# Attention block: the high halves of the float32r splits for x, att and qk are produced on the Vector engine instead of the Scalar engine

A Trainium2 kernel in raw Bass, reviewed for correctness before it was run.

## The reference

~~~python
import numpy as np
import jax
import jax.numpy as jnp
def _softmax(x, axis=-1):
    return jax.nn.softmax(x, axis=axis)
def _gelu(x):
    return jax.nn.gelu(x, approximate=True)
def _silu(x):
    return jax.nn.silu(x)
def _sigmoid(x):
    return jax.nn.sigmoid(x)
def _layernorm(x, axis=-1, eps=1e-05):
    m = jnp.mean(x, axis=axis, keepdims=True)
    v = jnp.var(x, axis=axis, keepdims=True)
    return (x - m) / jnp.sqrt(v + eps)
def _scatter_add(tgt, idx, src, axis=0):
    return tgt.at[idx].add(src)
def _segment_sum(src, seg, n):
    return jax.ops.segment_sum(src, seg, n)
kernel_name = 'mk_macaron_d1_jaxref_r4_01f609'
def setup_inputs(seed: int=0):
    np.random.seed(seed)
    _w = jnp.asarray
    def _L0_attn_setup():
        import jax, jax.numpy as jnp
        import numpy as np
        HEAD_NUM = 16
        NEG_BIG = 1000000.0
        key = jax.random.key(seed)
        ks = jax.random.split(key, 5)
        E = 256
        B, S = (1, 1024)
        x = jax.random.normal(ks[0], (B, S, E), dtype=jnp.float32)
        W1 = jax.random.normal(ks[1], (E, 3 * E), dtype=jnp.float32) * (1.0 / np.sqrt(E))
        b1 = jax.random.normal(ks[2], (3 * E,), dtype=jnp.float32) * 0.02
        Wp = jax.random.normal(ks[3], (E, E), dtype=jnp.float32) * (1.0 / np.sqrt(E))
        bp = jax.random.normal(ks[4], (E,), dtype=jnp.float32) * 0.02
        return {'x': x, 'W1': W1, 'b1': b1, 'Wp': Wp, 'bp': bp}
    _L0_attn_in = _L0_attn_setup()
    def _L0_ffn_setup():
        import jax, jax.numpy as jnp
        import numpy as np
        NUM_EXPERTS = 8
        EXPERT_CAPACITY = 2.0
        key = jax.random.key(seed)
        k1, k2, k3, k4 = jax.random.split(key, 4)
        B, T, C, H, E = (4, 1024, 256, 1024, NUM_EXPERTS)
        x = jax.random.normal(k1, (B, T, C), jnp.float32)
        gate_w = jax.random.normal(k2, (C, E), jnp.float32) * 0.02
        w1 = jax.random.normal(k3, (E, C, H), jnp.float32) * 0.02
        w2 = jax.random.normal(k4, (E, H, C), jnp.float32) * 0.02
        return {'x': x, 'gate_w': gate_w, 'w1': w1, 'w2': w2}
    _L0_ffn_in = _L0_ffn_setup()
    _d = {'L0_attn_x': _L0_attn_in['x'], 'L0_attn_W1': _L0_attn_in['W1'], 'L0_attn_b1': _L0_attn_in['b1'], 'L0_attn_Wp': _L0_attn_in['Wp'], 'L0_attn_bp': _L0_attn_in['bp'], 'L0_ffn_gate_w': _L0_ffn_in['gate_w'], 'L0_ffn_w1': _L0_ffn_in['w1'], 'L0_ffn_w2': _L0_ffn_in['w2']}
    _x0 = _d['L0_attn_x']
    _d['L0_attn_x'] = jax.random.normal(jax.random.fold_in(jax.random.key(seed), 1), (4, 1024, 256), dtype=_x0.dtype)
    del _x0
    return _d
def reference(L0_attn_x, L0_attn_W1, L0_attn_b1, L0_attn_Wp, L0_attn_bp, L0_ffn_gate_w, L0_ffn_w1, L0_ffn_w2):
    def _L0_attn_ref(x, W1, b1, Wp, bp):
        import jax, jax.numpy as jnp
        import numpy as np
        HEAD_NUM = 16
        NEG_BIG = 1000000.0
        B, S, E = x.shape
        H = HEAD_NUM
        d = E // H
        dk = jnp.asarray(d, x.dtype) ** 0.5
        h = x @ W1 + b1
        h = jnp.swapaxes(h.reshape(B, S, H, 3 * d), 1, 2)
        q, k, v = (h[..., :d], h[..., d:2 * d], h[..., 2 * d:])
        w = jnp.einsum('bhqd,bhkd->bhqk', q, k) / dk
        mask = jnp.tril(jnp.ones((S, S), dtype=x.dtype))
        w = jax.nn.softmax(w * mask - (1.0 - mask) * NEG_BIG, axis=-1)
        a = jnp.einsum('bhqk,bhkd->bhqd', w, v)
        a = jnp.swapaxes(a, 1, 2).reshape(B, S, E)
        return a @ Wp + bp
    def _L0_ffn_ref(x, gate_w, w1, w2):
        import jax, jax.numpy as jnp
        import numpy as np
        NUM_EXPERTS = 8
        EXPERT_CAPACITY = 2.0
        B, T, C = x.shape
        E = gate_w.shape[1]
        cap = int(EXPERT_CAPACITY * T / E)
        scores = jnp.einsum('BTC,CE->BTE', x, gate_w)
        probs = jax.nn.softmax(scores, axis=-1)
        probs_et = jnp.transpose(probs, (0, 2, 1))
        top_p, top_idx = jax.lax.top_k(probs_et, cap)
        xin = jnp.take_along_axis(x[:, None, :, :], top_idx[..., None], axis=2)
        h = jax.nn.gelu(jnp.einsum('BElC,ECH->BElH', xin, w1), approximate=False)
        y = jnp.einsum('BElH,EHC->BElC', h, w2)
        y = y * top_p[..., None]
        b_idx = jnp.arange(B)[:, None, None]
        out = jnp.zeros((B, T, C), x.dtype).at[b_idx, top_idx].add(y)
        return out
    x = L0_attn_x
    x = x + 0.5 * _L0_ffn_ref(_layernorm(x, axis=-1), L0_ffn_gate_w, L0_ffn_w1, L0_ffn_w2)
    x = x + _L0_attn_ref(_layernorm(x, axis=-1), L0_attn_W1, L0_attn_b1, L0_attn_Wp, L0_attn_bp)
    x = x + 0.5 * _L0_ffn_ref(_layernorm(x, axis=-1), L0_ffn_gate_w, L0_ffn_w1, L0_ffn_w2)
    return x
_drawn_inputs = setup_inputs
def setup_inputs(seed=0):
    import zlib
    import numpy as np
    out = dict(_drawn_inputs(seed))
    spreads = {}
    factors = {'L0_attn_bp': 2.937}
    for name, (base, spread) in spreads.items():
        noise = np.random.default_rng([zlib.crc32(name.encode()), seed]).standard_normal(out[name].shape)
        drawn = base * np.exp(spread * noise) if base else spread * noise
        out[name] = jnp.asarray(drawn.astype(out[name].dtype))
    for name, factor in factors.items():
        out[name] = (out[name] * factor).astype(out[name].dtype)
    return out
~~~

## The kernel before

This version passed the check below.

Parts that the change does not touch are left out, as marked.

~~~python
from contextlib import ExitStack
import concourse.bass as bass
from concourse import mybir
ALU = mybir.AluOpType
ACT = mybir.ActivationFunctionType
AX = mybir.AxisListType
F32 = mybir.dt.float32
F32R = mybir.dt.float32r
BF16 = mybir.dt.bfloat16
F16 = mybir.dt.float16
I32 = mybir.dt.int32
U32 = mybir.dt.uint32
P = 128
PAD = 32
BANK = 512
LN_EPS = 1e-5
DIGITS = 15
TOGETHER = 5
ds = bass.ds
class Shapes:
    def __init__(self, x, gate_w, w1):
        self.B, self.T, self.C = x.shape
# ... lines 23 to 58 left out
class Moments:
    DVE_STEPS = 3
# ... lines 61 to 69 left out
class Gate(Moments):
    DVE_STEPS = Moments.DVE_STEPS + 4
    def __init__(self, s, sb, sem, turn, score, tag, like=None):
        super().__init__(s, sb, sem, tag)
        self.turn, self.score = turn, score
# ... lines 75 to 93 left out
def gate_stats(g, dve, chain, x):
# ... lines 95 to 102 left out
    chain.settle()
    dve.tensor_scalar(g.ve[:], g.mv[:, :, 1], LN_EPS, None, ALU.add).then_inc(g.var_ready, 1)
def gate_rstd(g, pool, b, power):
    pool.wait_ge(g.var_ready, b + 1)
# ... lines 107 to 123 left out
def gate_score(g, pe, gate, wide):
# ... lines 125 to 129 left out
    last.then_inc(g.wide_ready, 1)
def gate_score_copy(g, dve, nth, wide):
    dve.wait_ge(g.wide_ready, nth + 1)
    dve.tensor_copy(g.wide[:], wide).then_inc(g.wide_copied, 1)
def gate_score_turn(g, pe, nth, score, ident):
    pe.wait_ge(g.wide_copied, nth + 1)
    for n in range(2):
        last = pe.transpose(score[:, n * P:(n + 1) * P], g.wide[:, n * P:(n + 1) * P], ident[:])
# ... lines 138 to 148 left out
def gate_softmax_front(g, dve, chain, score):
# ... lines 150 to 153 left out
    return dve.tensor_tensor(g.sub[:].rearrange("p (q n) e -> p q n e", n=2), by_tile(g, score),
                             split(g.top[:]).unsqueeze(3).to_broadcast([P, 4, 2, s.E]), ALU.subtract)
def gate_softmax_back(g, dve, chain, nth, prob, b):
    s = g.s
    dve.wait_ge(g.ex_ready, nth + 1)
    chain.did(dve.tensor_reduce(g.tot[:], g.ex[:], AX.X, ALU.add))
    chain.settle()
# ... lines 161 to 165 left out
    dve.tensor_copy(prob[:, ds(b * s.TT * s.E, s.TT * s.E)].rearrange("p (t e) -> p t e", t=s.TT),
                    g.row[:, :, s.C:s.ROW]).then_inc(g.prob_ready, 1)
def gate_table(g, sp, nth, table, b):
    s = g.s
    sp.wait_ge(g.prob_ready, nth + 1)
    dst = table.rearrange("(b t p) r -> b p t r", b=s.B, p=P)[b]
    sp.dma_start(dst, g.row[:]).then_inc(g.table_out, 16)
# ... lines 173 to 175 left out
def norm_block(nc, s, c, x, table, acc, prob):
    with ExitStack() as ctx:
        sb = lambda n, sh, d: ctx.enter_context(nc.sbuf_tensor(n, sh, d))
        ps = lambda n, sh: ctx.enter_context(nc.psum_tensor(n, sh, F32))
# ... lines 180 to 246 left out
class Constants:
    def __init__(self, nc, ctx, s, gate_w):
        sb = lambda n, sh, d: ctx.enter_context(nc.sbuf_tensor(n, sh, d))
        self.sem = lambda n: ctx.enter_context(nc.semaphore(n))
# ... lines 251 to 270 left out
    MADE = 8
# ... lines 272 to 310 left out
class Route:
    def __init__(self, nc, s, c, sb, sem, count, run, lists, prob, index):
        self.nc, self.s, self.c, self.prob, self.index = nc, s, c, prob, index
        B, E, TT, BE = s.B, s.E, s.TT, s.BE
# ... lines 315 to 330 left out
def route_search(r, dve):
    s, c = r.s, r.c
    B, TT, E = s.B, s.TT, s.E
# ... lines 334 to 382 left out
    chain.settle()
    dve.tensor_tensor(r.fits[:], r.taken[:], r.over[:], ALU.add).then_inc(r.tried, 1)
    dve.wait_ge(r.counted, DIGITS + 2)
    chain.did(dve.tensor_tensor(r.rank[:].rearrange("p e b t -> p b t e"),
# ... lines 387 to 429 left out
def route_index(r, dve, u, half):
    s = r.s
    dve.wait_ge(r.listed, u + 1)
    first = r.c.first[:].rearrange("p b h -> p (b h)")[:, half * s.Q:(half + 1) * s.Q]
    dve.tensor_tensor(r.index[:, ds(u * s.Q, s.Q)], r.lists, first, ALU.add).then_inc(r.index_ready, 1)
def experts_block(nc, s, c, w1, w2, table, acc, prob, index, tag):
    J, KC, Q, U, C, H = s.J, s.KC, s.Q, s.U, s.C, s.H
    W = Q * P
    WP = KC * H // J
    FIRST, LOOP = 2, 4
    LOOPS = (U - 2 * FIRST) // LOOP
    TURN_AT = 4
    HOT = 3
    with ExitStack() as ctx:
        sb = lambda n, sh, d: ctx.enter_context(nc.sbuf_tensor(n + tag, sh, d))
        ps = lambda n, sh: ctx.enter_context(nc.psum_tensor(n + tag, sh, F32))
# ... lines 446 to 481 left out
        def expert(u, k):
            return u // 2 if isinstance(u, int) else (u - k % 2) // 2
        def piece(weights_in, hi, lo, k, j):
            flat = lambda v: v.rearrange("p a b -> p (a b)")[:, j * WP:(j + 1) * WP]
            return flat(weights_in[:]), flat(hi[:, k]), flat(lo[:, k])
# ... lines 487 to 516 left out
        def _(pool):
# ... lines 518 to 521 left out
            def gather(u, k, reused=True):
# ... lines 523 to 532 left out
                for q in range(Q):
                    pool.indirect_dma_start(rows[:, k % 2, q, :], None, table,
                                            bass.IndirectOffsetOnAxis(lists[:, k % 4, q:q + 1], 0)
                                            ).then_inc(gathered[k % 2], 16)
            def add(u, k):
                pool.wait_ge(added[k % 2], added_total(u - 2, k))
                for q in range(Q):
# ... lines 540 to 612 left out
        def _(act):
            def rows_hi(u, k, reused=True):
                if reused:
                    act.wait_ge(up_done, J * (u - 1))
                for kc in range(KC):
                    act.wait_ge(turned, KC * u + kc + 1)
                    act.activation(xT_hi[:, k % 2, kc, :], turn[:, kc, :], ACT.Copy).then_inc(xs_hi_ready, 1)
            def w1_piece(e, eb, j):
                act.wait_ge(w1_loaded, 16 * (e + 1))
                whole, hi, _ = piece(w1_in, w1_hi, w1_lo, eb, j)
                act.activation(hi, whole, ACT.Copy).then_inc(w1_hi_ready, 1)
            def w2_piece(e, eb, j):
                act.wait_ge(w2_loaded, 16 * (e + 1))
                whole, hi, _ = piece(w2_in, w2_hi, w2_lo, eb, j)
                act.activation(hi, whole, ACT.Copy).then_inc(w2_hi_ready, 1)
            def body(u, k):
                for j in range(J):
# ... lines 630 to 649 left out
        def _(dve):
            def rows_lo(u, k, reused=True):
# ... lines 652 to 658 left out
                dve.tensor_scalar(gain[:, k, :], rows[:, k % 2, :, ds(C + expert(u, k), 1)].rearrange("p q a -> p (q a)"),
                                  0.5, None, ALU.mult).then_inc(gained, 1)
            def w1_piece(e, eb, j):
                dve.wait_ge(w1_hi_ready, J * e + j + 1)
                whole, hi, lo = piece(w1_in, w1_hi, w1_lo, eb, j)
                dve.tensor_tensor(lo, whole, hi.bitcast(F32), ALU.subtract).then_inc(w1_ready, 1)
            def w2_piece(e, eb, j):
                dve.wait_ge(w2_hi_ready, J * e + j + 1)
                whole, hi, lo = piece(w2_in, w2_hi, w2_lo, eb, j)
                dve.tensor_tensor(lo, whole, hi.bitcast(F32), ALU.subtract).then_inc(w2_ready, 1)
            def scale(u, k, q):
                if q == 0:
# ... lines 671 to 710 left out
class Segment:
    FILLS = ("x", "qk", "v", "max", "top", "out", "att", "proj", "row", "gate")
    HIGHS = ("x", "qk", "att")
    def __init__(self, steps, before=None):
        self.steps = list(steps)
        fills = [s for s in self.steps if s[0] in self.FILLS]
# ... lines 717 to 723 left out
class Banks:
    def __init__(self, seg, ring, filled, highs, per_batch, b):
# ... lines 726 to 728 left out
        self.first, self.high_first = seg.fill_first + again[0], seg.high_first + again[1]
    def bank(self, step):
        return (self.seg.fill_first + self.seg.fill_place[step]) % self.ring.depth
    def fill(self, pe, step):
        self.ring.wait_free(pe, self.first + self.seg.fill_place[step])
        return self.bank(step)
    def take(self, eng, step):
        eng.wait_ge(self.filled, self.first + self.seg.fill_place[step] + 1)
        return self.bank(step)
# ... lines 738 to 741 left out
def attention_block(nc, s, c, x1, W1, b1, Wp, bp, x2, table, prob):
    B, T, C, TT, KC = s.B, s.T, s.C, s.TT, s.KC
    NH, G, D = 16, 4, 16
    HG = NH // G
    PART = 3 * D
    ROWS = 4 * D
    STACKING = 16 * 4
    SPILLING = 16 * 5
    VW = D + 1
    HALF = BANK
    HT = HALF // P
    SCALE = 1.0 / D ** 0.5
    NS = 2
    NX = 3
    SETS = [(half, kt) for half in range(2) for kt in range(HT * (half + 1))]
    N = len(SETS)
    LAST = (HT - 1, N - 1)
    def products(tiles):
        return [(h, qt, k0, min(k0 + BANK, (qt + 1) * P)) for h in range(G) for qt in tiles for k0 in range(0, (qt + 1) * P, BANK)]
    EARLY, LATE = products(range(HT)), products(range(HT, TT))
    SIZES = [G * (HALF - max(kt - HT * half, 0) * P + HALF // 2) for half, kt in SETS[:N - 2]]
# ... lines 763 to 765 left out
    SHARES = spread_over(EARLY, SIZES[:3]) + spread_over(LATE, SIZES[3:])
    assert len(SHARES) == N - 2
    WEIGH_AT = 3
    TURNS = [(ch, half) for ch in range(KC) for half in range(2)]
    PAIRS = TT // 2
# ... lines 771 to 807 left out
    X = [("x", ch, half) for ch, half in TURNS]
    VALUES = [("v", n) for n in range(PAIRS)]
    ATT = [("att", ch, half) for ch, half in TURNS]
    PROJ = [("proj", t) for t in range(TT)]
    ROW = [("row", ch, half) for ch, half in TURNS]
    RESIDUAL = {(1, 1): [("residual",)], (2, 0): [("bias",)]}
    NEXT = {(1, 0): [("load",)], (1, 5): [("stats",)], (1, 6): [("norm",)], (1, 8): X[:2], (1, 9): X[2:],
            (3, 6): VALUES[0:1], (3, 8): VALUES[1:2], (3, 10): VALUES[2:3], (4, 0): VALUES[3:]}
    TAIL = {(4, 4): ATT, (4, 5): PROJ[:4], (4, 6): PROJ[4:] + [("send",)], (4, 7): [("gate_stats",)],
            (4, 8): [("rows",)], (4, 9): ROW, (4, 11): [("gate",)]}
    HEAD = Segment([("load",), ("weights",), ("stats",), ("split",), ("norm",)] + X + [("ready",), ("qk", 4, 0), ("qk", 4, 1), ("spill", 4)]
# ... lines 819 to 821 left out
    LOOP = Segment(once([s for g in (1, 2, 3, 4) for s in group(g)], {**RESIDUAL, **NEXT, **TAIL}), HEAD)
    END = Segment(list(once([s for g in (1, 2, 3) for s in group(g, ahead=g < 3, nxt=g < 2)], RESIDUAL))
                  + [("weigh", 3, N - 1), ("sums", 3, 1), ("out", 3, 1)] + ATT + PROJ
                  + [("send",), ("gate_stats",), ("rows",)] + ROW + [("gate",)], HEAD)
    with ExitStack() as ctx:
        sb = lambda n, sh, d: ctx.enter_context(nc.sbuf_tensor(n + "_a", sh, d))
        ps = lambda n, sh: ctx.enter_context(nc.psum_tensor(n + "_a", sh, F32))
        sem = lambda n: c.sem(n + "_a")
        bankA, bankB, bankO = ps("bankA", [P, 3, BANK]), ps("bankB", [P, 4, BANK]), ps("bankO", [P, 1, BANK])
        gsb = lambda n, sh, d: ctx.enter_context(nc.sbuf_tensor(n, sh, d))
# ... lines 832 to 843 left out
        bo = sb("bo", [P, C], F32)
        qk_hi, qk_lo = (sb(n, [P, T], F32R) for n in ("qk_hi", "qk_lo"))
        sq, sk = (sb(n, [P, NS, G, T], F32R) for n in ("sq", "sk"))
        val = sb("val", [P, TT, NH * VW + 16], F32)
# ... lines 848 to 853 left out
        q_rows = nc.dram_tensor("q_rows", (NS, 2 * D + 1, G, T), F32).ap()
        k_rows = nc.dram_tensor("k_rows", (NS, 3 * D, G, T), F32).ap()
        A_filled, B_filled, O_filled = sem("A_filled"), sem("B_filled"), sem("O_filled")
        ringA, ringB, ringO = Ring(sem("A_free"), 3), Ring(sem("B_free"), 4), Ring(sem("O_free"), 1)
        w_loaded, w_hi_ready, w_ready, b_loaded, filled, padded, zero_out = (
            sem(n) for n in ("w_loaded", "w_hi_ready", "w_ready", "b_loaded", "filled", "padded", "zero_out"))
        x_loaded, res_loaded, an_ready, hi_ready = (sem(n) for n in ("x_loaded", "res_loaded", "an_ready", "hi_ready"))
        stacked = [[sem(f"stacked{k}{half}") for half in range(2)] for k in range(NS)]
        spilled, top_in = sem("spilled"), [sem(f"top_in{k}") for k in range(NS)]
        ntop_ready, masked, ex_used = (sem(n) for n in ("ntop_ready", "masked", "ex_used"))
        att_dve, sp_steps, pool_steps, biased, x2_ready, x2_out = (
            sem(n) for n in ("att_dve", "sp_steps", "pool_steps", "biased", "x2_ready", "x2_out"))
        DIAG = 2 * HT
        x1_v = x1.rearrange("(b t p) c -> b p t c", b=B, p=P)
        x2_v = x2.rearrange("(b t p) c -> b p t c", b=B, p=P)
        def banks(seg, b):
            return Banks(seg, ringA, A_filled, hi_ready, (LOOP.fills, LOOP.highs), b)
        def nth(g, b):
            return HG * b + g
        def turn_of(g, b):
            return (HG // NS) * b + g // NS + 1
        def cols(i):
            half, kt = SETS[i]
            return max(kt - HT * half, 0) * P
        def crosses(i):
            half, kt = SETS[i]
            return kt + 1 if kt >= HT * half else 0
        def score_bank(g, b, i, h):
            return G * (N * nth(g, b) + i) + h
        def bank_of(i, h):
            return (G * i + h) % 4
# ... lines 885 to 887 left out
        SPLITS = [(W1_in[:, k, :, part * D:(part + 1) * D].rearrange("p (a g) r -> p a g r", g=G),
# ... lines 889 to 893 left out
        BIASES = 2 * HG + 2
        block = ctx.enter_context(nc.Block())
        @block.sync
        def _(sp):
            def walk(seg, b):
                A = banks(seg, b)
                for step in seg.steps:
# ... lines 901 to 903 left out
                    elif kind == "weights":
                        sp.dma_start(W1_in.rearrange("p k h r -> p k (h r)"), W1.rearrange("(k p) n -> p k n", p=P)).then_inc(w_loaded, 16)
                        sp.dma_start(Wp_in, Wp.rearrange("(k p) n -> p k n", p=P)).then_inc(w_loaded, 16)
                        with nc.allow_non_contiguous_dma(reason="biases, a few hundred bytes each"):
                            for a in range(HG):
                                for part in range(2):
                                    sp.dma_start(bqk[part * G * D:(part + 1) * G * D, a:a + 1],
                                                 b1.rearrange("(a g s r) -> a s g r", a=HG, g=G, r=D)[a, part].unsqueeze(2)).then_inc(b_loaded, 16)
                            sp.dma_start(bv[:], b1.rearrange("(h r) -> h r", h=NH)[:, 2 * D:PART].unsqueeze(0).to_broadcast([P, NH, D])
                                         ).then_inc(b_loaded, 16)
# ... lines 914 to 923 left out
                    elif kind == "spill":
                        g, k = a[0], a[0] % NS
                        A.wait_emptied(sp, ("qk", g, 1))
                        sp.sem_inc(sp_steps, 1)
                        if seg is not HEAD or g > 5:
                            for half in range(2):
                                sp.wait_ge(stacked[k][half], STACKING * turn_of(g - 2, b))
                                sp.sem_inc(sp_steps, 1)
                        for row, rows, part, first in ((0, q_rows, qk_hi, 0), (D, q_rows, qk_lo, 0), (0, k_rows, qk_hi, G * D),
                                                       (D, k_rows, qk_lo, G * D), (2 * D, k_rows, qk_hi, G * D)):
                            sp.dma_start(rows[k, row:row + D].rearrange("r h t -> h r t"),
                                         part[first:first + G * D, :].bitcast(F32)).then_inc(spilled, 16)
                    elif kind == "stack":
                        g, half = a
                        k, cut = g % NS, slice(half * HALF, (half + 1) * HALF)
                        sp.wait_ge(spilled, SPILLING * (nth(g, b) + 1))
                        sp.sem_inc(sp_steps, 1)
                        if (seg is not HEAD) or g > 5:
                            sp.wait_ge(ex_used, N * nth(g - 2, b) + (2 * HT if half == 0 else N))
                        for row, stack, rows, first, n in ((0, sq, q_rows, 0, 2 * D), (2 * D, sq, q_rows, 0, 2 * D + 1),
                                                           (0, sk, k_rows, 0, 2 * D), (2 * D, sk, k_rows, D, 2 * D)):
                            sp.dma_start(stack[row:row + n, k, :, cut].bitcast(F32),
                                         rows[k, first:first + n, :, cut]).then_inc(stacked[k][half], 16)
                    elif kind == "top":
                        g, k = a[0], a[0] % NS
# ... lines 949 to 959 left out
            sp.sem_inc(x2_out, 16)
            walk(HEAD, -1)
            with sp.Fori(0, B - 1) as b:
                walk(LOOP, b)
# ... lines 964 to 967 left out
        def _(pool):
            def walk(seg, b):
                for step in seg.steps:
# ... lines 971 to 980 left out
                    elif kind == "gate_stats":
                        gate_rstd(g_, pool, b, c.power)
                    elif kind == "bias":
                        pool.wait_ge(res_loaded, 16 * (b + 1))
                        pool.tensor_tensor(xres[:], xres[:], bo[:].unsqueeze(1).to_broadcast([P, TT, C]), ALU.add).then_inc(biased, 1)
                    elif kind == "weigh" and crosses(a[1]):
                        g, i = a
                        ringB.wait_emptied(pool, score_bank(g, b, i, G - 1))
                        pool.sem_inc(pool_steps, 1)
                        pool.affine_select(out=ex[:, i % NX, :, 0:P], in_=ex[:, i % NX, :, 0:P], compare_op=ALU.is_ge,
                                           fill=0.0, base=0, pattern=[[0, G], [1, P]],
                                           channel_multiplier=-1).then_inc(masked, 1)
            walk(HEAD, -1)
            with pool.Fori(0, B - 1) as b:
                walk(LOOP, b)
            walk(END, B - 1)
        @block.tensor
        def _(pe):
            def split3(out, lhs, rhs, n, last):
                pe.matmul(out, lhs[0], rhs[0], start=(n == 0), stop=False)
                pe.matmul(out, lhs[0], rhs[1], start=False, stop=False)
                return pe.matmul(out, lhs[1], rhs[0], start=False, stop=last)
            def rows_by(bank, xs, ws, t):
                for ch in range(KC):
                    cut = slice(t * P, (t + 1) * P)
                    last = split3(bank, (xs[0][:, ch, cut], xs[1][:, ch, cut]), (ws[0][:, ch], ws[1][:, ch]), ch, ch == KC - 1)
                return last
            def walk(seg, b):
                A = banks(seg, b)
                for step in seg.steps:
                    kind, a = step[0], step[1:]
                    if kind in ("x", "att", "row"):
                        src = {"x": xin, "att": att, "row": g_.row}[kind]
                        ch, half = a
                        if a == TURNS[0]:
                            if kind == "x":
                                pe.wait_ge(an_ready, b + 2)
                            elif kind == "att":
                                A.wait_emptied(pe, ("out", 3, 1))
                            else:
                                pe.wait_ge(g_.row_ready, b + 1)
                        k = A.fill(pe, step)
                        for t in range(HT):
                            last = pe.transpose(bankA[:, k, t * P:(t + 1) * P],
                                                src[:, HT * half + t, ch * P:(ch + 1) * P], c.ident[:])
                        last.then_inc(A_filled, 1)
                    elif kind == "ready":
                        pe.wait_ge(w_ready, len(SPLITS))
                    elif kind == "qk":
                        g, half = a
                        if seg is HEAD and g == 4:
                            A.wait_emptied(pe, X[-1])
                        k = A.fill(pe, step)
                        for ch in range(KC):
                            cut = slice(half * HALF, (half + 1) * HALF)
                            last = split3(bankA[:, k, :], (wqk_hi[:, ch, g % HG, :], wqk_lo[:, ch, g % HG, :]),
                                          (xT_hi[:, ch, cut], xT_lo[:, ch, cut]), ch, ch == KC - 1)
                        last.then_inc(A_filled, 1)
                    elif kind == "v":
                        k = A.fill(pe, step)
                        for n in range(2):
                            last = rows_by(bankA[:, k, n * C:(n + 1) * C], (xT_hi, xT_lo), (wv_hi, wv_lo), 2 * a[0] + n)
                        last.then_inc(A_filled, 1)
                    elif kind == "proj":
                        if a[0] == 0:
                            A.wait_emptied(pe, ATT[-1])
                        k = A.fill(pe, step)
                        rows_by(bankA[:, k, 0:C], (rT_hi, rT_lo), (wp_hi, wp_lo), a[0]).then_inc(A_filled, 1)
                    elif kind == "max":
                        g, h, qt, k0, k1 = a
                        for half, first in ((0, EARLY[0]), (1, LATE[0])):
                            if a[1:] == first:
                                pe.wait_ge(stacked[g % NS][half], STACKING * turn_of(g, b))
                        if seg is HEAD and a == (4,) + EARLY[0]:
                            pe.wait_ge(filled, 2)
                            pe.wait_ge(padded, 2)
                        k = A.fill(pe, step)
                        crossing = k1 == (qt + 1) * P
                        last = pe.matmul(bankA[:, k, 0:k1 - k0], sq[:, g % NS, h, qt * P:(qt + 1) * P],
                                         sk[:, g % NS, h, k0:k1], start=True, stop=not crossing)
                        if crossing:
                            last = pe.matmul(bankA[:, k, k1 - k0 - P:k1 - k0], c.identb[:], c.later[:], start=False, stop=True)
                        last.then_inc(A_filled, 1)
                    elif kind == "top":
                        pe.wait_ge(ntop_ready, nth(a[0], b) + 1)
                        k = A.fill(pe, step)
                        pe.transpose(bankA[0:G * TT, k, 0:P], ntop[:], c.ident[:]).then_inc(A_filled, 1)
                    elif kind == "scores":
                        g, i, h = a
                        if i == 0 and h == 0:
                            pe.wait_ge(top_in[g % NS], 16 * turn_of(g, b))
                        half, kt = SETS[i]
                        q0 = half * HALF + cols(i)
                        ringB.wait_free(pe, score_bank(g, b, i, h))
                        pe.matmul(bankB[:, bank_of(i, h), 0:HALF - cols(i)], sk[:, g % NS, h, kt * P:(kt + 1) * P],
                                  sq[:, g % NS, h, q0:(half + 1) * HALF], start=True, stop=True).then_inc(B_filled, 1)
                    elif kind == "weigh":
                        g, i = a
                        half, kt = SETS[i]
                        ringB.wait_emptied(pe, score_bank(g, b, i, G - 1))
                        if crosses(i):
                            pe.wait_ge(masked, DIAG * nth(g, b) + crosses(i))
                        if kt == 0:
                            ringO.wait_free(pe, 2 * nth(g, b) + half)
                        for h in range(G):
                            v0 = VW * (g % HG * G + h)
                            last = pe.matmul(bankO[32 * h:32 * (h + 1), 0, cols(i):HALF], val[:, kt, v0:v0 + 32],
                                             ex[:, i % NX, h, 0:HALF - cols(i)], start=(kt == 0), stop=(i == LAST[half]))
                        last.then_inc(ex_used, 1)
                    elif kind == "out":
                        g, half = a
                        ringO.wait_emptied(pe, 2 * nth(g, b) + half)
                        k = A.fill(pe, step)
                        for t in range(HT):
                            q0 = half * HALF + t * P
                            last = pe.transpose(bankA[:, k, t * P:(t + 1) * P], oT[:, q0:q0 + P], c.ident[:])
                        last.then_inc(A_filled, 1)
                    elif kind == "gate":
                        A.wait_emptied(pe, ROW[-1])
                        k = A.fill(pe, step)
                        gate_score(g_, pe, c.gate, bankA[:, k, 0:2 * P])
                        gate_score_turn(g_, pe, b, bankA[:, k, 2 * P:4 * P], c.ident).then_inc(A_filled, 1)
            walk(HEAD, -1)
            with pe.Fori(0, B - 1) as b:
                walk(LOOP, b)
            walk(END, B - 1)
        @block.scalar
        def _(act):
            def walk(seg, b):
                A = banks(seg, b)
                for step in seg.steps:
                    kind, a = step[0], step[1:]
                    if kind == "weights":
                        act.wait_ge(w_loaded, 32)
                        for whole, hi, _ in SPLITS:
                            act.activation(hi, whole, ACT.Copy).then_inc(w_hi_ready, 1)
                        act.wait_ge(b_loaded, 16 * BIASES)
                    elif kind in ("x", "att"):
                        k = A.take(act, step)
                        ch, half = a
                        to = xT_hi if kind == "x" else rT_hi
                        act.activation(to[:, ch, half * HALF:(half + 1) * HALF], bankA[:, k, :], ACT.Copy).then_inc(hi_ready, 1)
                    elif kind == "qk":
                        g, half = a
                        k = A.take(act, step)
                        if half == 0 and not (seg is HEAD and g == 4):
                            act.wait_ge(spilled, SPILLING * nth(g, b))
                        act.activation(qk_hi[:, half * HALF:(half + 1) * HALF], bankA[:, k, :], ACT.Identity,
                                       bias=bqk[:, g % HG:g % HG + 1]).then_inc(hi_ready, 1)
                    elif kind == "scores":
                        g, i, h = a
                        act.wait_ge(B_filled, score_bank(g, b, i, h) + 1)
                        if h == 0 and not (seg is HEAD and i < NX):
                            act.wait_ge(ex_used, N * nth(g, b) + i - NX + 1)
                        ringB.emptied(act.activation(ex[:, i % NX, h, 0:HALF - cols(i)],
                                                     bankB[:, bank_of(i, h), 0:HALF - cols(i)], ACT.Exp, scale=SCALE))
                    elif kind == "sums":
                        g, half = a
                        act.wait_ge(ex_used, N * nth(g, b) + LAST[half] + 1)
                        ringO.emptied(act.activation(oT[:, half * HALF:(half + 1) * HALF], bankO[:, 0, :], ACT.Copy))
                    elif kind == "gate":
                        A.wait_emptied(act, step)
                        act.activation(g_.ex[:], g_.sub[:], ACT.Exp).then_inc(g_.ex_ready, 1)
            walk(HEAD, -1)
            with act.Fori(0, B - 1) as b:
                walk(LOOP, b)
            walk(END, B - 1)
        @block.vector
        def _(dve):
            def walk(seg, b):
                A = banks(seg, b)
                norm = Chain(dve, m1.dve, Moments.DVE_STEPS * (b + 1))
                gate = Chain(dve, g_.dve, Gate.DVE_STEPS * b)
                for step in seg.steps:
                    kind, a = step[0], step[1:]
                    if kind == "split":
                        for n, (whole, hi, lo) in enumerate(SPLITS):
                            dve.wait_ge(w_hi_ready, n + 1)
                            dve.tensor_tensor(lo, whole, hi.bitcast(F32), ALU.subtract).then_inc(w_ready, 1)
                        dve.memset(tops[:], -3e38).then_inc(padded, 1)
                        dve.memset(val[:], 1.0).then_inc(padded, 1)
                        dve.wait_ge(padded, 2)
                        dve.wait_ge(w_ready, len(SPLITS))
                    elif kind == "stats":
                        dve.wait_ge(x_loaded, 16 * (b + 2))
                        gate_stats(m1, dve, norm, xin)
                    elif kind == "norm":
                        dve.wait_ge(m1.rstd_ready, b + 2)
                        for t in range(TT):
                            last = dve.tensor_scalar(xin[:, t, :], xin[:, t, :], m1.mv[:, t, 0:1], m1.rstd[:, t:t + 1],
                                                     ALU.subtract, ALU.mult)
                        last.then_inc(an_ready, 1)
                    elif kind in ("x", "att"):
                        ch, half = a
                        hi, lo = (xT_hi, xT_lo) if kind == "x" else (rT_hi, rT_lo)
                        cut = slice(half * HALF, (half + 1) * HALF)
                        A.wait_high(dve, step)
                        ringA.emptied(dve.tensor_tensor(lo[:, ch, cut], bankA[:, A.bank(step), :], hi[:, ch, cut].bitcast(F32),
                                                        ALU.subtract))
                    elif kind == "qk":
                        g, half = a
                        cut = slice(half * HALF, (half + 1) * HALF)
                        A.wait_high(dve, step)
                        ringA.emptied(dve.scalar_tensor_tensor(qk_lo[:, cut], bankA[:, A.bank(step), :], bqk[:, g % HG:g % HG + 1],
                                                               qk_hi[:, cut].bitcast(F32), ALU.add, ALU.subtract))
                    elif kind == "v":
                        k = A.take(dve, step)
                        ringA.emptied(dve.tensor_tensor(
                            val[:, 2 * a[0]:2 * a[0] + 2, 0:NH * VW].rearrange("p n (h w) -> p n h w", w=VW)[:, :, :, 0:D],
                            bankA[:, k, :].rearrange("p (n h d) -> p n h d", n=2, d=D),
                            bv[:].unsqueeze(1).to_broadcast([P, 2, NH, D]), ALU.add))
                    elif kind == "max":
                        g, h, qt, k0, k1 = a
                        k = A.take(dve, step)
                        ringA.emptied(dve.tensor_reduce(tops[:, h, qt, k0 // BANK:k0 // BANK + 1], bankA[:, k, 0:k1 - k0],
                                                        AX.X, ALU.max))
                        if a[1:] == LATE[-1]:
                            A.wait_emptied(dve, step)
                            dve.tensor_reduce(ntop[:].rearrange("p (g t) -> p g t", g=G), tops[:], AX.X, ALU.max,
                                              negate=True).then_inc(ntop_ready, 1)
                    elif kind == "top":
                        k = A.take(dve, step)
                        g = a[0]
                        if not (seg is HEAD and g == 4):
                            dve.wait_ge(top_in[(g - 1) % NS], 16 * turn_of(g - 1, b))
                        ringA.emptied(dve.tensor_copy(ntopT[:], bankA[0:G * TT, k, 0:P]))
                    elif kind == "out":
                        g, half = a
                        k = A.take(dve, step)
                        sums = bankA[:, k, :].rearrange("p (t g d) -> p t g d", t=HT, g=G)
                        dve.reciprocal(inv[:, half].unsqueeze(3), sums[:, :, :, D:D + 1]).then_inc(att_dve, 1)
                        dve.wait_ge(att_dve, 2 * nth(g, b) + half + 1)
                        to = att[:, HT * half:HT * (half + 1), g % HG * G * D:(g % HG + 1) * G * D]
                        ringA.emptied(dve.tensor_tensor(to.rearrange("p t (g d) -> p t g d", g=G), sums[:, :, :, 0:D],
                                                        inv[:, half].unsqueeze(3).to_broadcast([P, HT, G, D]), ALU.mult))
                    elif kind == "proj":
                        if a[0] == 0:
                            dve.wait_ge(biased, b + 1)
                        k = A.take(dve, step)
                        ringA.emptied(dve.tensor_tensor(xres[:, a[0], :], bankA[:, k, 0:C], xres[:, a[0], :], ALU.add))
                    elif kind == "send":
                        A.wait_emptied(dve, PROJ[-1])
                        dve.sem_inc(x2_ready, 1)
                    elif kind == "gate_stats":
                        gate_stats(g_, dve, gate, xres)
                    elif kind == "rows":
                        gate_rows(g_, dve, b, xres)
                    elif kind == "row":
                        k = A.take(dve, step)
                        ringA.emptied(dve.tensor_copy(g_.xT[:, a[0], a[1] * HALF:(a[1] + 1) * HALF], bankA[:, k, :]))
                    elif kind == "gate":
                        k = A.bank(step)
                        gate_score_copy(g_, dve, b, bankA[:, k, 0:2 * P])
                        A.take(dve, step)
                        ringA.emptied(gate_softmax_front(g_, dve, gate, bankA[:, k, 2 * P:4 * P]))
                        gate_softmax_back(g_, dve, gate, b, prob, b)
                assert norm.n in (0, Moments.DVE_STEPS) and gate.n in (0, Gate.DVE_STEPS)
            walk(HEAD, -1)
            with dve.Fori(0, B - 1) as b:
                walk(LOOP, b)
            walk(END, B - 1)
def macaron_layer(nc, x, W1, b1, Wp, bp, gate_w, w1, w2, out):
    s = Shapes(x, gate_w, w1)
    with ExitStack() as ctx:
        c = Constants(nc, ctx, s, gate_w)
        prob = ctx.enter_context(nc.sbuf_tensor("prob", [P, s.BE * s.TT], F32))
        index = ctx.enter_context(nc.sbuf_tensor("index", [P, s.E * s.ST], U32))
        table = nc.dram_tensor("table", (s.B * s.T, s.ROW), F32).ap()
        x1 = nc.dram_tensor("x1", (s.B * s.T, s.C), F32).ap()
# ... lines 1250 to 1254 left out
_INS = ["L0_attn_x", "L0_attn_W1", "L0_attn_b1", "L0_attn_Wp", "L0_attn_bp", "L0_ffn_gate_w", "L0_ffn_w1", "L0_ffn_w2"]
_OUTS = [((4, 1024, 256), "float32")]
def kernel(**inputs):
# ... lines 1258 to 1263 left out
    for name in _INS:
        a = _np.ascontiguousarray(inputs[name])
        arrays[f"in_{name}_dram"] = a
        args.append(nc.dram_tensor(f"in_{name}_dram", a.shape, _mybir.dt.from_np(a.dtype), kind="ExternalInput").ap())
    for i, (shape, dtype) in enumerate(_OUTS):
        dt = _mybir.dt.from_np(_np.dtype(dtype))
        args.append(nc.dram_tensor(f"out_{i}_dram", shape, dt, kind="ExternalOutput").ap())
# ... lines 1271 to 1275 left out
~~~

## The change

The attention block splits its activations into a float32r high part and a residual low part. Until now the Scalar engine made the high part from PSUM and the Vector engine made the low part. This version makes both parts on the Vector engine: a `tensor_copy` for `x` and `att`, and a `tensor_scalar` that adds the per-partition bias for `qk`. That leaves the Scalar engine, after its `weights` step, to the softmax exponentials and the copies of the sums, and the bank ring and `hi_ready` counts stay as they were.

~~~diff
--- before.py
+++ after.py
@@ -1114,20 +1114,8 @@
                         act.wait_ge(w_loaded, 32)
                         for whole, hi, _ in SPLITS:
                             act.activation(hi, whole, ACT.Copy).then_inc(w_hi_ready, 1)
                         act.wait_ge(b_loaded, 16 * BIASES)
-                    elif kind in ("x", "att"):
-                        k = A.take(act, step)
-                        ch, half = a
-                        to = xT_hi if kind == "x" else rT_hi
-                        act.activation(to[:, ch, half * HALF:(half + 1) * HALF], bankA[:, k, :], ACT.Copy).then_inc(hi_ready, 1)
-                    elif kind == "qk":
-                        g, half = a
-                        k = A.take(act, step)
-                        if half == 0 and not (seg is HEAD and g == 4):
-                            act.wait_ge(spilled, SPILLING * nth(g, b))
-                        act.activation(qk_hi[:, half * HALF:(half + 1) * HALF], bankA[:, k, :], ACT.Identity,
-                                       bias=bqk[:, g % HG:g % HG + 1]).then_inc(hi_ready, 1)
                     elif kind == "scores":
                         g, i, h = a
                         act.wait_ge(B_filled, score_bank(g, b, i, h) + 1)
                         if h == 0 and not (seg is HEAD and i < NX):
@@ -1173,14 +1161,21 @@
                     elif kind in ("x", "att"):
                         ch, half = a
                         hi, lo = (xT_hi, xT_lo) if kind == "x" else (rT_hi, rT_lo)
                         cut = slice(half * HALF, (half + 1) * HALF)
+                        A.take(dve, step)
+                        dve.tensor_copy(hi[:, ch, cut], bankA[:, A.bank(step), :]).then_inc(hi_ready, 1)
                         A.wait_high(dve, step)
                         ringA.emptied(dve.tensor_tensor(lo[:, ch, cut], bankA[:, A.bank(step), :], hi[:, ch, cut].bitcast(F32),
                                                         ALU.subtract))
                     elif kind == "qk":
                         g, half = a
                         cut = slice(half * HALF, (half + 1) * HALF)
+                        A.take(dve, step)
+                        if half == 0 and not (seg is HEAD and g == 4):
+                            dve.wait_ge(spilled, SPILLING * nth(g, b))
+                        dve.tensor_scalar(qk_hi[:, cut], bankA[:, A.bank(step), :], bqk[:, g % HG:g % HG + 1], None,
+                                          ALU.add).then_inc(hi_ready, 1)
                         A.wait_high(dve, step)
                         ringA.emptied(dve.scalar_tensor_tensor(qk_lo[:, cut], bankA[:, A.bank(step), :], bqk[:, g % HG:g % HG + 1],
                                                                qk_hi[:, cut].bitcast(F32), ALU.add, ALU.subtract))
                     elif kind == "v":
~~~

## The check

The check is the build for the chip, then a run in the instruction-level simulator with its race detector on. The run must end, and the outputs must be finite and agree with the reference within bounds. The ways it can end:

A. it passes
B. a data race: two accesses to the same memory (SBUF, PSUM or DRAM) that nothing orders, a PSUM bank conflict among them
C. a semaphore race: a wait that different increments can meet, or an increment or clear that is not ordered with a wait and can change what the wait sees
D. deadlock or hang: instructions wait on each other for ever, whether the build finds the cycle, the simulator stops, or the run times out
E. NaN or inf turns up in an output or on the way
F. wrong values: finite, but they differ from the reference by more than the check allows
G. a read of memory that was never written or still holds another tile's data, or an access out of bounds
H. the build refuses the kernel: no space, an operand or instruction that the hardware rules do not allow, or a check of the builder such as low-precision accumulation
I. the chip stops the program with an error

## The review, before the run

**Bank ring and `hi_ready`.** `A.take(dve, step)` waits for the PE fill before the first PSUM read. `ringA.emptied` sits on the later low-half instruction, so a bank is not freed before both reads. Each `x`, `att` and `qk` step still gives exactly one `hi_ready` increment in step order, now from one engine, so the `wait_high` counts hold on every trip. Safe.

**Same-engine read after write.** The low-half instruction reads `hi`, which the preceding Vector instruction wrote. `A.wait_high(dve, step)` lies between them and waits for that instruction's completion increment. Safe.

**Reuse of `qk_hi`.** The spill DMAs of the previous group read it. The wait `dve.wait_ge(spilled, SPILLING * nth(g, b))` moved along with the write. For HEAD, g = 4, b = -1, `nth` is 0, so skipping it is right. The next spill waits for `("qk", g, 1)` to be emptied, which follows both high writes. Safe.

**Reuse of `xT_hi` and `rT_hi`.** Earlier PE reads precede the transposes in PE order, and `A_filled` carries that to the Vector engine, as it did to the Scalar engine. New readers on PE rely on `A_free`, which follows both halves. Safe.

**Deadlock.** The Vector engine was already held by `hi_ready` behind the Scalar engine's `spilled` wait. Holding it directly adds no cycle, and the Scalar engine now waits for less.

**Build and numerics.** Each new instruction has one PSUM tensor input. Float32r output from the Vector engine is already used for the low parts. `bqk` is an fp32 `[P, 1]` pointer scalar, which the Trainium skill's page "VectorE: DVE Perf Modes" allows. The low half is computed from the stored high half, so it absorbs a rounding difference.

**Bias loads: the least trusted place.** `bqk` is filled by 2·HG = 8 small DMAs and `bv` by another, all incrementing `b_loaded`. With `BIASES = 2 * HG + 2` = 10, the full count is 160. The only visible wait is the Scalar engine's `act.wait_ge(b_loaded, 16 * BIASES)`, at the end of its `weights` step. The vector block is shown whole and never waits on `b_loaded`.

Before the change this was enough. The Scalar engine waited for the biases, later produced a high half and incremented `hi_ready`. The Vector engine's `wait_high` therefore came after the bias loads, and its reads of `bqk` and `bv` were covered through that chain. Now `hi_ready` comes from the Vector engine itself, so the chain is cut.

The other routes to the first read, `("qk", 4, 0)` in HEAD, do not replace it:
- `w_hi_ready` is incremented by the split activations, which stand before the `b_loaded` wait, so it proves only `w_loaded`.
- PE's `w_ready` and `an_ready` waits are met by the Vector engine.
- `x_loaded` belongs to the load issued before `weights`, and `rstd_ready` comes from the pool's work on the moments.
- HEAD's fills up to here are four `x` and two `qk`. All are emptied by the Vector engine, so ring A imports nothing from the Scalar engine.
- `spilled` is skipped in this step, and its DMAs come later.

So the DMA writes of `bqk` and the new `dve.tensor_scalar(qk_hi[:, cut], ..., bqk[:, g % HG:g % HG + 1], ...)` are unordered. The following `scalar_tensor_tensor` has the same problem, and an early `v` step may have it for `bv`. The weight splits and norm probably give the small loads time to land, so the values may be right. A race detector judges order, not luck.

The pool's read of `bo` in `bias` stays ordered: earlier `weigh` steps wait for `ringB` to be emptied by the Scalar engine, after its `b_loaded` wait.

The remedy is a `dve.wait_ge(b_loaded, 16 * BIASES)` before the first `qk` step. The remaining doubt is whether a hidden pool or sync line supplies this order.

Chances: A 6%, B 84%, C 2%, D 1%, E 1%, F 2%, G 2%, H 2%, I 0%.

Forecast: B

## The result

The version failed with a data race.

~~~text
RaceCondition: Single-core race (core 0)
READ(bqk_a) without proper synchronization with prior op WRITE(bqk_a) that updates b_loaded_a to 16, but this READ only waited on b_loaded_a >= 0. The prior op is SDMA packets on HWDGE queue of SP (qSPDynamicHW) engines 0,1,2,3 (#29 on engine 0).
Prior Instruction I-5172 :  SP DMACopy out=[dt.float32@bqk_a_set:[[4, 64], [1, 1], [1, 1]]] in=[dt.float32@in_L0_attn_b1_dram_set:[[48, 4], [1, 16], [1, 1]]] queue=qSPDynamicHW mode=Copy oob_is_err=True cce_op=AluOpType.bypass single_packet=False ant_dge_precooked=False  update:S[b_loaded_a]+=16
Current Instruction I-11836 : DVE TensorScalarPtr wait:S[A_filled_a]>=5 out=[dt.float32r@qk_hi_a_set:[[1024, 128], [1, 512]]] in=[dt.float32@bankA_a_set+512:[[1536, 128], [1, 512]], dt.float32@bqk_a_set:[[4, 128], [1, 1]]] op0=AluOpType.add reverse0=False op1=AluOpType.bypass reverse1=False apply_transpose=False is_tensor_scalar_addr=False is_scalar_tensor_tensor=False is_tensor_tensor_scan=False negate_second_output=False  update:S[hi_ready_a]++1
~~~

## The repair

A later version passed the same check. Against the failing version:

~~~diff
--- before.py
+++ after.py
@@ -1143,18 +1143,19 @@
                     kind, a = step[0], step[1:]
                     if kind == "split":
                         for n, (whole, hi, lo) in enumerate(SPLITS):
                             dve.wait_ge(w_hi_ready, n + 1)
                             dve.tensor_tensor(lo, whole, hi.bitcast(F32), ALU.subtract).then_inc(w_ready, 1)
                         dve.memset(tops[:], -3e38).then_inc(padded, 1)
                         dve.memset(val[:], 1.0).then_inc(padded, 1)
                         dve.wait_ge(padded, 2)
                         dve.wait_ge(w_ready, len(SPLITS))
+                        dve.wait_ge(b_loaded, 16 * BIASES)
                     elif kind == "stats":
                         dve.wait_ge(x_loaded, 16 * (b + 2))
                         gate_stats(m1, dve, norm, xin)
                     elif kind == "norm":
                         dve.wait_ge(m1.rstd_ready, b + 2)
                         for t in range(TT):
                             last = dve.tensor_scalar(xin[:, t, :], xin[:, t, :], m1.mv[:, t, 0:1], m1.rstd[:, t:t + 1],
                                                      ALU.subtract, ALU.mult)
                         last.then_inc(an_ready, 1)
~~~

## Why

The `bqk` tile is filled once, by SP in its `weights` step, with DMAs that each end in `.then_inc(b_loaded, 16)`. `BIASES = 2 * HG + 2` with `HG` = 4 makes ten such loads, so the full count is 160. Eight of them fill `bqk` and one fills `bv`. The tenth stands in lines left out.

The only `b_loaded` wait printed in the failing version is the Scalar engine's `act.wait_ge(b_loaded, 16 * BIASES)`. Before the change that one wait also covered the Vector engine. The Scalar engine passed it, then produced the high halves and incremented `hi_ready`. The Vector engine's `A.wait_high(dve, step)` followed that increment, so its read of `bqk` came after the loads through two links.

The change moved the high halves, and with them the `hi_ready` increments, onto the Vector engine. `wait_high` now waits for the Vector engine's own increment and brings in nothing from the Scalar engine. The wait for the biases stayed behind on an engine that, in the lines shown, no longer reads them.

The message fits the first `qk` step. HEAD's bank A fills begin with the four steps of `X`, so `("qk", 4, 0)` is the fifth fill. `A.take` then waits for `A_filled` at 5, in bank 4 mod 3 = 1. The tool prints `wait:S[A_filled_a]>=5` and `bankA_a_set+512`, which is bank 1 at 512 columns per bank. The instruction is `TensorScalarPtr` with `op0=AluOpType.add` and output `qk_hi_a_set`, which is the new `dve.tensor_scalar`. Its scalar is `bqk[:, 0:1]`, because `g % HG` is 0.

The prior write goes to 64 partitions at column 0 and brings `b_loaded_a` to 16. That is the first of the ten loads, `part` 0 and `a` 0. The tool found `b_loaded_a >= 0` for the reader, so no path of waits led from any bias load to it.

The repair adds `dve.wait_ge(b_loaded, 16 * BIASES)` at the end of the Vector engine's `split` step. In HEAD, `split` stands before `norm`, `X` and the first `qk`. The engine runs its program in order, so all its later reads of `bqk` and `bv` come after the wait. The value 160 is the sum of all ten loads, so it cannot be met while one is outstanding. The printed biases are loaded once, so one wait before the loop serves every trip. This is a real order between writer and reader, not a way of silencing the check.

Nothing else differs in the repair. The new `A.take` waits, the moved `spilled` wait, the `hi_ready` counts and the place of `ringA.emptied` remain, and the later version passed with them.

The `scalar_tensor_tensor` that follows reads the same `bqk` column and lacked the same order. The run names only the first read. Whether the first `v` step's read of `bv` would also have been reported is not settled, since HEAD's later steps are left out. What the Scalar engine's remaining `b_loaded` wait still protects is not settled either. Removing it is not run.

## On a chip

The missing order is real on a chip: the Trainium skill's page "DMA: Bandwidth & Descriptors" gives the completion semaphore as the ordering for DMA data, and the reader did not wait on it. If the load landed late, the first group's `qk` values would be made with whatever lay in `bqk`. How likely that is on a chip, where the weight splits and the norm run before the read, is not shown.

## The review in hindsight

The review named the fault, the instruction, the wait that was missing and the letter. The deciding step was to ask what the old Vector reads of `bqk` had rested on: "The Vector engine's `wait_high` therefore came after the bias loads", followed by "Now `hi_ready` comes from the Vector engine itself, so the chain is cut."

It then went through the other routes to the first read one by one. The point that `w_hi_ready` is incremented before the `b_loaded` wait closes the most tempting of them, since the Vector engine does wait on the Scalar engine there.

One detail was loose. It counted "four `x` and two `qk`" fills up to the first read, where only the four `x` fills and the first `qk` fill stand. The message's `A_filled_a>=5` shows this, and the argument does not depend on it.

The remedy it gave, a wait on the full count before the first `qk` step, is the one the later version took.

## What to carry to other kernels

When work moves from one engine to another, list every wait the old engine passed before that work, not only those inside the moved branch, and find for each operand what orders its write before the new reader. A semaphore that used to cross engines may have carried order for other data, and once the same engine both increments it and waits on it, that order no longer comes through it. Constants loaded once at the start are easy to lose this way, because their single wait can stand far from any use.
